# A change to a kernel

A Trainium2 kernel in raw Bass. Each change is traced through the code before it is run; then its result is given, and at the end why.

## The inputs

From the reference program:

~~~python
kernel_name = 'mk_gps_d1_gnn_r8_ed7cc2'
~~~

The reference program's inputs, by name, type and shape:

~~~text
x: float32 [6250, 256]
src: int32 [106250]
dst: int32 [106250]
L0_gnn_init_w1: float32 [2, 256, 128]
L0_gnn_w1: float32 [2, 128, 128]
L0_gnn_root_w1: float32 [2, 256, 128]
L0_gnn_b1: float32 [2, 128]
L0_gnn_init_w2: float32 [2, 128, 64]
L0_gnn_w2: float32 [2, 64, 64]
L0_gnn_root_w2: float32 [2, 128, 64]
L0_gnn_b2: float32 [2, 64]
L0_gnn_fc1_w: float32 [64, 128]
L0_gnn_fc1_b: float32 [128]
L0_gnn_fc2_w: float32 [128, 256]
L0_gnn_fc2_b: float32 [256]
L0_mix_wq: float32 [256, 256]
L0_mix_wk: float32 [256, 256]
L0_mix_wv: float32 [256, 256]
L0_mix_wo: float32 [256, 256]
L0_mix_bo: float32 [256]
L0_mix_ln_k_g: float32 [64]
L0_mix_ln_k_b: float32 [64]
L0_mix_ln_v_g: float32 [64]
L0_mix_ln_v_b: float32 [64]
L0_ffn_router_w1: float32 [256, 128]
L0_ffn_router_b1: float32 [128]
L0_ffn_router_w2: float32 [128, 6]
L0_ffn_router_b2: float32 [6]
L0_ffn_expert_w1: float32 [6, 256, 256]
L0_ffn_expert_b1: float32 [6, 256]
L0_ffn_expert_w2: float32 [6, 256, 256]
L0_ffn_expert_b2: float32 [6, 256]
L0_ffn_expert_w3: float32 [6, 256, 256]
L0_ffn_expert_b3: float32 [6, 256]
~~~

## The kernel

This version passes the check below. Parts that the changes do not touch are left out, as marked.

~~~python
from contextlib import ExitStack
import concourse.bass as bass
from concourse import mybir
ALU = mybir.AluOpType
ACT = mybir.ActivationFunctionType
X = mybir.AxisListType.X
F32 = mybir.dt.float32
F16 = mybir.dt.float16
I32 = mybir.dt.int32
DVE = mybir.EngineType.DVE
PE = mybir.EngineType.PE
P = 128
N = 6250
E = 106250
D = 256
TILES = -(-N // P)
NP = TILES * P
LAST = N - (TILES - 1) * P
WIN = 448
WINS = NP // WIN
# ... lines 21 to 25 left out
SUB = 7
CHUNKS = P * SUB
ROW = SUB * P
FULL = E // ROW
EMPTY = -(-E // P) + 1
BATCHES = TILES // SUB
NOWHERE = 8191
PIECES = 7
PT = TILES // PIECES
EPS = 1e-5
EXPERTS = 6
class Steps:
    def __init__(self, eng, sem, base=0):
        self.eng, self.sem, self.base, self.n = eng, sem, base, 0
    def done(self, ins):
        ins.then_inc(self.sem, 1)
        self.n += 1
    def settle(self):
        self.eng.wait_ge(self.sem, self.base + self.n)
    def then(self, ins):
        self.done(ins)
        self.settle()
def gps_layer(nc, a, out):
    def dram(name, shape, dt):
        return nc.dram_tensor(name, shape, dt, kind="Internal").ap()
    adj_d = dram("adj_d", (WINS, P, TILES * WIN), F16)
# ... lines 52 to 54 left out
    dinv_d = dram("dinv_d", (TILES, P), F32)
    xnT_d = dram("xnT_d", (P, 2 * NP), F32)
    root1_d = dram("root1_d", (P, 2 * NP), F32)
    with ExitStack() as whole:
        def sem(name):
            return whole.enter_context(nc.semaphore(name))
        def keep(name, shape, dt):
            return whole.enter_context(nc.sbuf_tensor(name, shape, dt))
        ident = keep("ident", [P, P], F32)
        dinv = keep("dinv", [P, TILES], F32)
# ... lines 65 to 68 left out
        with ExitStack() as ph:
            def sb(name, shape, dt):
                return ph.enter_context(nc.sbuf_tensor(name, shape, dt))
# ... lines 72 to 79 left out
            low = sb("low", [P, SUB], F32)
            high = sb("high", [P, SUB], F32)
# ... lines 82 to 97 left out
            with nc.Block() as block:
                @block.sync
                def _(sp):
                    sp.wait_ge(e_pad, 2)
                    for rows, flat in ((src_i, a["src"]), (dst_i, a["dst"])):
                        sp.dma_start(rows[0:FULL, :], flat[0:FULL * ROW].rearrange("(p x) -> p x", x=ROW)).then_inc(e_in, 16)
                        sp.dma_start(rows[FULL:FULL + 1, 0:E - FULL * ROW],
                                     flat[FULL * ROW:E].rearrange("(p x) -> p x", p=1)).then_inc(e_in, 16)
                    sp.wait_ge(e_low, 2)
                    sp.dma_start(chunk_lo_d[:, :], low[:, :]).then_inc(e_lowd, 16)
                    sp.dma_start(chunk_hi_d[:, :], high[:, :]).then_inc(e_lowd, 16)
                    sp.wait_ge(e_lowd, 32)
                    for to, of in ((low_b, chunk_lo_d), (high_b, chunk_hi_d)):
                        row = of.rearrange("p (o j) -> o (p j)", o=1)
                        sp.dma_start(to[:, :], row.broadcast_to([P, CHUNKS])).then_inc(e_lowb, 16)
                    sp.wait_ge(e_bnd, 1)
                    sp.dma_start(bounds_d[:, :], bounds_i[:, :]).then_inc(e_bndd, 16)
                    sp.wait_ge(e_bndd, 16)
                    sp.dma_start(bounds[:, :], bounds_d.rearrange("p (o j) -> o (p j)", o=1)[:, 0:GROUPS * 2]).then_inc(e_bndb, 16)
                    sp.wait_ge(e_bndb, 16)
                @block.gpsimd
                def _(pool):
                    nc.gpsimd.iota(g_first[:, :], [[G, SUB]], base=0, channel_multiplier=G * SUB, allow_small_or_imprecise_dtypes=True).then_inc(e_const, 1)
                    nc.gpsimd.iota(g_last[:, :], [[G, SUB]], base=G - 1, channel_multiplier=G * SUB, allow_small_or_imprecise_dtypes=True).then_inc(e_const, 1)
                    nc.gpsimd.iota(from_end[:, :], [[-1, CHUNKS]], base=EMPTY, channel_multiplier=0, allow_small_or_imprecise_dtypes=True).then_inc(e_const, 1)
                    nc.gpsimd.iota(from_start[:, :], [[1, CHUNKS]], base=1, channel_multiplier=0, allow_small_or_imprecise_dtypes=True).then_inc(e_const, 1)
                    nc.gpsimd.memset(ident[:, :], 0.0).then_inc(e_const, 1)
                    pool.wait_ge(e_const, 5)
                    nc.gpsimd.affine_select(out=ident[:, :], in_=ident[:, :], compare_op=ALU.not_equal, fill=1.0, base=0,
                                            pattern=[[-1, P]], channel_multiplier=1).then_inc(e_const, 1)
                @block.vector
                def _(dve):
# ... lines 130 to 141 left out
                    for i, (col, at) in enumerate(((key_col, 0), (key_col, 4), (lane_col, 0), (lane_col, 4))):
                        w = min(4, SUB - at)
                        dve.wait_ge(e_turn, i + 1)
                        to = col[:, :].rearrange("e (p j) -> e j p", j=SUB)[:, at:at + w, :]
# ... lines 146 to 158 left out
                def _(pe):
                    pe.wait_ge(e_const, 6)
                    pe.wait_ge(e_tab, 2)
                    for i, (rows, at) in enumerate(((key_f, 0), (key_f, 4), (lane_f, 0), (lane_f, 4))):
                        for j in range(at, min(at + 4, SUB)):
                            t = nc.tensor.transpose(turned[i][:, j - at, :], rows[:, j * P:(j + 1) * P], ident[:, :])
                        t.then_inc(e_turn, 1)
        with ExitStack() as ph:
            def sb(name, shape, dt):
                return ph.enter_context(nc.sbuf_tensor(name, shape, dt))
# ... lines 169 to 194 left out
            def group_bounds(engine, turn):
                _, v = nc.values_load_multi_w_load_instructions(
# ... lines 197 to 199 left out
            with nc.Block() as block:
                @block.gpsimd
                def _(pool):
                    nc.gpsimd.iota(iota_f[:, :], [[1, COLS]], base=0, channel_multiplier=0, allow_small_or_imprecise_dtypes=True).then_inc(b_const, 1)
                    nc.gpsimd.iota(g_base[:, :], [[COLS, GROUPS]], base=0, channel_multiplier=0, allow_small_or_imprecise_dtypes=True).then_inc(b_const, 1)
                    nc.gpsimd.memset(stage[:, 1, :, :], 0.0).then_inc(b_const, 1)
                @block.vector
                def _(dve):
# ... lines 208 to 253 left out
                def _(pe):
# ... lines 255 to 299 left out
                    with pe.Fori(0, TURNS) as t:
                        degrees(1, t * (TILES // TURNS)).then_inc(b_deg, 1)
                    pe.wait_ge(b_degout, WINS + 2)
# ... lines 303 to 306 left out
                    nc.tensor.transpose(dinvT_ps[0:TILES, :], dinv[:, :], ident[:, :]).then_inc(b_dT, 1)
                @block.scalar
                def _(act):
                    act.sem_inc(b_free, BANKS)
                    act.sem_inc(b_degout, 1)
                    def degrees_out(w):
                        act.wait_ge(b_deg, (w + 1) * TURNS)
                        nc.scalar.activation(deg_row[0:1, bass.ds(w * WIN, WIN)], deg_ps[0:1, :], ACT.Copy).then_inc(b_degout, 1)
                    act.wait_ge(b_const, 8)
                    with act.Fori(0, WINS // 2) as pair:
                        for buf in range(2):
                            w = pair * 2 + buf
                            act.wait_ge(b_stored[buf], pair * 16 + 16)
                            with act.Fori(0, TURNS) as t:
                                for u in range(GPI):
                                    g = (w * TURNS + t) * GPI + u
                                    act.wait_ge(b_used, g * 2 + (2 + RING))
                                    nc.scalar.activation(stage[:, buf, :, bass.ds((t * GPI + u) * G, G)],
                                                         group_ps[u % BANKS][:, :].rearrange("p (d h) -> p h d", d=G), ACT.Copy).then_inc(b_free, 1)
                            degrees_out(w)
                    degrees_out(WINS)
                    act.wait_ge(b_sq, 1)
                    nc.scalar.activation(dn[:, 2, :], dn[:, 1, :], ACT.Sqrt).then_inc(b_sq, 1)
                @block.sync
                def _(sp):
                    for stored in b_stored:
                        sp.sem_inc(stored, 16)
                    with sp.Fori(0, WINS // 2) as pair:
                        for buf in range(2):
                            w = pair * 2 + buf
                            row = sp.snap(w)
                            sp.wait_ge(b_free, (w + 1) * (WIN // G) + BANKS)
                            sp.dma_start(adj_d[bass.ds(row, 1), :, :].rearrange("o p x -> (o p) x"),
                                         stage[:, buf, :, :].rearrange("p h n -> p (h n)")).then_inc(b_stored[buf], 16)
                    for stored in b_stored:
                        sp.wait_ge(stored, 16 * (WINS // 2 + 1))
                    sp.wait_ge(b_dTs, 1)
                    sp.dma_start(dinv_d[:, :], dinvT[:, :]).then_inc(b_dd, 16)
# ... lines 345 to 358 stand in the diff
        def sb(name, shape, dt=F32):
            return ph.enter_context(nc.sbuf_tensor(name, shape, dt))
        x_all = split[:, :, :, :].rearrange("p j s c -> p (j s c)").bitcast(F32).rearrange("p (j f) -> p j f", f=D)
        xn = sb("xn", [P, SUB, D])
        stats = sb("stats", [P, TILES, 6])
        moments = sb("moments", [P, 2, TILES])
        var = sb("var", [P, TILES])
        inv = sb("inv", [P, TILES])
        root = sb("root", [P, TILES])
        rstd = sb("rstd", [P, TILES])
        shift = sb("shift", [P, TILES])
        tp = [ph.enter_context(nc.psum_tensor(f"n_tp{i}", [P, 2, P], F32)) for i in range(SUB)]
        n_pad, n_in, n_st, n_v, n_sq, n_xn, n_tp, n_out, n_store = (
            sem(n) for n in ("n_padded", "n_loaded", "n_stats", "n_steps", "n_roots", "n_normed", "n_turned", "n_copied", "n_stored"))
        with nc.Block() as block:
            @block.sync
            def _(sp):
                sp.wait_ge(n_pad, 1)
                sp.dma_start(x_all[:, 0:TILES - 1, :], a["x"][0:(TILES - 1) * P, :].rearrange("(j p) f -> p j f", p=P)).then_inc(n_in, 16)
                sp.dma_start(x_all[0:LAST, TILES - 1, :], a["x"][(TILES - 1) * P:N, :]).then_inc(n_in, 16)
                sp.wait_ge(n_out, TILES + SUB)
                sp.dma_start(xnT_d[:, :], xnT[:, :, :].rearrange("p k n -> p (k n)")).then_inc(n_store, 16)
                sp.wait_ge(n_store, 16)
            @block.vector
            def _(dve):
                nc.vector.memset(x_all[:, TILES - 1, :], 0.0).then_inc(n_pad, 1)
                dve.wait_ge(n_in, 32)
                with dve.Fori(0, BATCHES) as i:
                    for u in range(SUB):
                        nc.vector.bn_stats(stats[:, bass.ds(i * SUB + u, 1), :].rearrange("p o s -> p (o s)"),
                                           x_all[:, bass.ds(i * SUB + u, 1), :].rearrange("p o s -> p (o s)")).then_inc(n_st, 1)
                dve.wait_ge(n_st, TILES)
# ... lines 391 to 396 left out
                with dve.Fori(0, BATCHES) as i:
                    for u in range(SUB):
                        j = i * SUB + u
                        dve.wait_ge(n_tp, j + 1)
                        nc.vector.tensor_scalar(xn[:, u, :], x_all[:, bass.ds(j, 1), :].rearrange("p o s -> p (o s)"), rstd[:, bass.ds(j, 1)],
                                                shift[:, bass.ds(j, 1)], ALU.mult, ALU.add).then_inc(n_xn, 1)
            @block.tensor
            def _(pe):
                pe.sem_inc(n_tp, SUB)
                with pe.Fori(0, BATCHES) as i:
                    for u in range(SUB):
                        j = i * SUB + u
                        pe.wait_ge(n_xn, j + 1)
                        pe.wait_ge(n_out, j + 1)
                        nc.tensor.transpose(tp[u][:, 0, :], xn[:, u, 0:P], ident[:, :])
                        nc.tensor.transpose(tp[u][:, 1, :], xn[:, u, P:D], ident[:, :]).then_inc(n_tp, 1)
            @block.scalar
            def _(act):
                act.sem_inc(n_out, SUB)
                act.wait_ge(n_sq, 1)
                nc.scalar.activation(root[:, :], inv[:, :], ACT.Sqrt).then_inc(n_sq, 1)
                with act.Fori(0, BATCHES) as i:
                    for u in range(SUB):
                        j = i * SUB + u
                        act.wait_ge(n_tp, j + (SUB + 1))
                        nc.scalar.activation(xnT[:, :, bass.ds(j * P, P)], tp[u][:, :, :], ACT.Copy).then_inc(n_out, 1)
    with ExitStack() as ph:
        def sb(name, shape, dt=F32):
            return ph.enter_context(nc.sbuf_tensor(name, shape, dt))
# ... lines 426 to 442 left out
        kv_ps = [ph.enter_context(nc.psum_tensor(f"kv_ps{i}", [P, 2 * D], F32)) for i in range(2)]
        h_ps = [ph.enter_context(nc.psum_tensor(f"h_ps{i}", [P, D], F32)) for i in range(2)]
# ... lines 445 to 452 left out
        with nc.Block() as block:
            @block.sync
            def _(sp):
# ... lines 456 to 468 left out
                with sp.Fori(0, WINS // 2) as pair:
                    for b in range(2):
                        at = sp.snap((pair * 2 + b) * WIN)
# ... lines 472 to 476 left out
            def _(pool):
                def broad(t):
                    return t[:, :, :].rearrange("p h e -> p (h e)").unsqueeze(1).broadcast_to([P, SUB, 2 * D])
                pool.wait_ge(f_in, 16 * loads)
                with pool.Fori(0, BATCHES) as i:
                    for u in range(SUB):
                        j = i * SUB + u
                        pool.wait_ge(f_pr, j + 1)
                        nc.gpsimd.tensor_copy(xs[:, u, :, :], xnT[:, :, bass.ds(j * P, P)]).then_inc(f_xs, 1)
                    pool.wait_ge(f_v, (i + 1) * 9)
                    nc.gpsimd.tensor_tensor(kv[:, :, :], kv[:, :, :], broad(ln_g), ALU.mult).then_inc(f_p, 1)
                    pool.wait_ge(f_p, i * 2 + 1)
                    nc.gpsimd.tensor_tensor(kv[:, :, :], kv[:, :, :], broad(ln_b), ALU.add).then_inc(f_p, 1)
            @block.scalar
            def _(act):
# ... lines 492 to 522 left out
            def _(dve):
# ... lines 524 to 526 left out
                with dve.Fori(0, BATCHES) as i:
                    for u in range(SUB):
                        j = i * SUB + u
                        dve.wait_ge(f_pr, j + (SUB + 1))
                        hi = split[:, bass.ds(j, 1), 0, :].rearrange("p o c -> p (o c)")
                        lo = split[:, bass.ds(j, 1), 1, :].rearrange("p o c -> p (o c)")
# ... lines 533 to 537 left out
                    rows = kv[:, :, :].rearrange("p u (h e) -> p (u h) e", e=64)
# ... lines 539 to 553 left out
                dve.wait_ge(f_kv, BATCHES + 1)
# ... lines 555 to 561 left out
                for c in range(2):
                    dve.wait_ge(f_m, c + 3)
                    nc.vector.tensor_copy(mix[:, c, :], kv_ps[c][:, 0:D]).then_inc(f_mc, 1)
            @block.tensor
            def _(pe):
                pe.wait_ge(f_in, 16 * loads)
                pe.wait_ge(f_z, 2)
                for n in range(3):
                    for oc in range(2):
                        for kc in range(2):
                            if n < 2:
                                to = kv_ps[n][:, kc * D + oc * P:kc * D + (oc + 1) * P]
                            else:
                                to = h_ps[kc][:, oc * P:(oc + 1) * P]
# ... lines 576 to 579 left out
                pe.sem_inc(f_pr, SUB)
                pe.sem_inc(f_kv, 1)
                def products(base, count, last):
                    for u in range(count):
                        rows = LAST if last and u == count - 1 else P
# ... lines 585 to 588 left out
                def project(i):
                    for u in range(SUB):
                        j = i * SUB + u
                        pe.wait_ge(f_xs, j + 1)
                        pe.wait_ge(f_kc, j + 1)
                        pe.wait_ge(f_hf, j + 1)
                        for k in range(2):
                            nc.tensor.matmul(kv_ps[u % 2][:, :], xs[:, u, k, :], w_kvT[:, k, :], start=(k == 0), stop=(k == 1))
                        for k in range(2):
                            m = nc.tensor.matmul(h_ps[u % 2][:, :], xs[:, u, k, :], w_init[:, k, :, :].rearrange("p s g -> p (s g)"),
                                                 start=(k == 0), stop=(k == 1))
                        m.then_inc(f_pr, 1)
                with pe.Fori(0, BATCHES - 1) as i:
                    project(i)
                    pe.wait_ge(f_p, i * 2 + 2)
                    products(i, SUB, False)
                project(BATCHES - 1)
                pe.wait_ge(f_p, 2 * BATCHES)
                products(BATCHES - 1, SUB, True)
                with pe.Fori(0, WINS) as w:
                    for s in range(2):
                        pe.wait_ge(f_rc, w * 2 + (s + 1))
                        for k in range(2):
                            m = nc.tensor.matmul(r_ps[s][:, :], w_root[:, k, s, :], xnT[:, k, bass.ds(w * WIN, WIN)], start=(k == 0), stop=(k == 1))
                        m.then_inc(f_rt, 1)
                pe.wait_ge(f_mc, 4)
                for c in range(2):
                    nc.tensor.matmul(h_ps[c][:, :], bd[:, c, :], w_nat[:, 3, c, :], start=True, stop=True).then_inc(f_m, 1)
                pe.wait_ge(f_mc, 6)
                for d in range(2):
                    for c in range(2):
# ... lines 620 to 792 stand in the diff
    v.then(tt(diff, stats[:, :, 1], stats[:, :, 4], ALU.subtract))
    v.then(tt(var, stats[:, :, 2], stats[:, :, 5], ALU.add))
    v.then(tt(diff, diff, diff, ALU.mult))
    v.then(nc.vector.tensor_scalar(var, var, 1.0 / D, EPS, ALU.mult, ALU.add))
    v.then(nc.vector.scalar_tensor_tensor(var, diff, 0.25, var, ALU.mult, ALU.add))
def newton(nc, v, to, root, var):
    v.then(nc.vector.tensor_tensor(to, root, root, ALU.mult))
    v.then(nc.vector.scalar_tensor_tensor(to, to, -0.5, var, ALU.mult, ALU.mult))
    v.then(nc.vector.scalar_tensor_tensor(to, to, 1.5, root, ALU.add, ALU.mult))
def final(nc, a, out, sem, ident, mix, hidden, xnT_d):
    HB = 2
    EXP = EXPERTS
    with ExitStack() as ph:
        def sb(name, shape, dt=F32):
            return ph.enter_context(nc.sbuf_tensor(name, shape, dt))
        fc1 = sb("fc1", [P, P])
        fc1_b = sb("fc1_b", [P, 1])
        fc2 = sb("fc2", [P, D])
        bias = sb("bias", [P, 2, D])
        rw1 = sb("rw1", [P, 2, P])
        rb1 = sb("rb1", [P, 1])
# ... lines 814 to 841 left out
        w_full = [sem(f"wide_full{i}") for i in range(WIDE)]
        w_empty = [sem(f"wide_empty{i}") for i in range(WIDE)]
        s_full = [sem(f"slim_full{i}") for i in range(SLIM)]
        s_empty = [sem(f"slim_empty{i}") for i in range(SLIM)]
        l_in, l_xt, l_xT, l_pool, l_v, l_sq, l_xln, l_lg, l_ex, l_out, l_xfree, l_rw = (
            sem(n) for n in ("l_weights", "l_x_in", "l_xT_in", "l_pool", "l_steps", "l_roots", "l_normed", "l_logits", "l_exps",
# ... lines 848 to 864 left out
        def fill(pe, key, i):
            ps, full, empty, turn = bank_of(key, i)
            pe.wait_ge(empty, turn)
            return ps, full
        def take(eng, key, i):
            ps, full, empty, turn = bank_of(key, i)
            eng.wait_ge(full, turn)
            return ps, empty
        def drained(eng, key, i):
            _, _, empty, turn = bank_of(key, i)
# ... lines 875 to 877 left out
        with nc.Block() as block:
            @block.sync
            def _(sp):
# ... lines 881 to 898 left out
                def load(i, rows):
                    at = sp.snap(i * ROW) if i is not BATCHES - 1 else (BATCHES - 1) * ROW
# ... lines 901 to 905 left out
                def store(i, rows):
                    at = sp.snap(i * ROW) if i is not BATCHES - 1 else (BATCHES - 1) * ROW
# ... lines 908 to 920 left out
            def _(pool):
                nc.gpsimd.iota(iota6[:, :, :], [[0, SUB], [1, EXP]], base=-EXP, channel_multiplier=0, allow_small_or_imprecise_dtypes=True).then_inc(l_pool, 1)
            @block.scalar
            def _(act):
# ... lines 925 to 958 left out
            def _(dve):
# ... lines 960 to 967 left out
                with dve.Fori(0, BATCHES) as i:
# ... lines 969 to 979 left out
                    tt(x2[:, :, :], xt[:, :, :], bias[:, 0, :].unsqueeze(1).broadcast_to([P, SUB, D]), ALU.add).then_inc(l_xfree, 1)
                    dve.wait_ge(l_xfree, i + 2)
                    for u in range(SUB):
                        ps, empty = take(dve, ("rec", u), i)
                        tt(x2[:, u, :], x2[:, u, :], ps[:, 0:D], ALU.add).then_inc(empty, 1)
# ... lines 985 to 993 left out
                    for u in range(SUB):
                        nc.vector.tensor_scalar(xl[:, u, :], x2[:, u, :], m7[:, 3, u:u + 1], m7[:, 4, u:u + 1], ALU.mult, ALU.add).then_inc(l_xln, 1)
                    dve.wait_ge(l_xln, i * SUB + SUB)
                    ps, empty = take(dve, ("logit", 0), i)
                    tt(lg[:, :, :], ps[:, 0:SUB * EXP].rearrange("p (u e) -> p u e", e=EXP), rb2[:, :].unsqueeze(1).broadcast_to([P, SUB, EXP]), ALU.add).then_inc(empty, 1)
                    drained(dve, ("logit", 0), i)
                    v.then(red(m7[:, 5, :], lg[:, :, :], X, ALU.max))
                    tt(lg[:, :, :], lg[:, :, :], every(5), ALU.subtract).then_inc(l_lg, 1)
# ... lines 1002 to 1010 left out
                    tt(m7[:, 6, :], m7[:, 7, :], m7[:, 5, :], ALU.subtract).then_inc(l_lg, 1)
# ... lines 1012 to 1017 left out
                    tt(rw[:, :, :], one1[:, :, :], one2[:, :, :], ALU.add).then_inc(l_rw, 1)
                    dve.wait_ge(l_rw, i + 1)
                    for u in range(SUB):
                        ps, empty = take(dve, ("b3", u), i)
                        tt(x2[:, u, :], x2[:, u, :], ps[:, 0:D], ALU.add).then_inc(empty, 1)
                    for e in range(EXP):
                        for u in range(SUB):
                            drained(dve, ("b3", u) if e == 0 else ("3", e - 1, u), i)
                            ps, empty = take(dve, ("3", e, u), i)
                            nc.vector.scalar_tensor_tensor(x2[:, u, :], ps[:, 0:D], rw[:, u, e:e + 1], x2[:, u, :], ALU.mult, ALU.add).then_inc(empty, 1)
                    assert v.n == V, v.n
            @block.tensor
            def _(pe):
                pe.wait_ge(l_v, 3)
                with pe.Fori(0, BATCHES) as i:
                    mm = nc.tensor.matmul
                    def dense(n, e, weights, rows):
                        for hc in range(2):
                            for h in range(HB):
                                ps, full = fill(pe, (n, e, hc, h), i)
                                for c in range(2):
                                    if n == "2":
                                        drained(pe, ("1", e, c, h), i)
                                    m = mm(ps[:, :], weights[:, e, c, hc * P:(hc + 1) * P], rows[:, c, h * WIN:(h + 1) * WIN], start=(c == 0), stop=(c == 1))
                                m.then_inc(full, 1)
                    def last_layer(e):
                        for c in range(2):
                            for h in range(HB):
                                drained(pe, ("2", e, c, h), i)
                        for u in range(SUB):
                            ps, full = fill(pe, ("3", e, u), i)
                            for c in range(2):
                                m = mm(ps[:, 0:D], h2[:, c, u * P:(u + 1) * P], ew[2][:, e, c, :], start=(c == 0), stop=(c == 1))
# ... lines 1051 to 1057 stand in the diff
                    for u in range(SUB):
                        ps, full = fill(pe, ("rec", u), i)
                        q = slice(u * P, (u + 1) * P)
                        mm(ps[:, 0:D], dT[:, q], fc2[:, :], start=True, stop=False)
                        mm(ps[:, 0:D], xT[:, 0, q], mix[:, 0, :], start=False, stop=False)
                        mm(ps[:, 0:D], xT[:, 1, q], mix[:, 1, :], start=False, stop=True).then_inc(full, 1)
                    for u in range(SUB):
                        pe.wait_ge(l_xln, i * SUB + (u + 1))
                        ps, full = fill(pe, ("turn", u), i)
                        nc.tensor.transpose(ps[:, 0:P], xl[:, u, 0:P], ident[:, :])
                        nc.tensor.transpose(ps[:, P:D], xl[:, u, P:D], ident[:, :]).then_inc(full, 1)
                    for u in range(SUB - SLIM, SUB):
                        drained(pe, ("turn", u), i)
                    for h in range(HB):
                        ps, full = fill(pe, ("r", h), i)
                        for c in range(2):
                            m = mm(ps[:, :], rw1[:, c, :], xlT[:, c, h * WIN:(h + 1) * WIN], start=(c == 0), stop=(c == 1))
                        m.then_inc(full, 1)
                    for h in range(HB):
                        drained(pe, ("r", h), i)
                    ps, full = fill(pe, ("logit", 0), i)
                    for u in range(SUB):
                        m = mm(ps[:, u * EXP:(u + 1) * EXP], rhT[:, u * P:(u + 1) * P], rw2[:, :], start=True, stop=True)
                    m.then_inc(full, 1)
# ... lines 1082 to 1084 left out
                    for g in range(2):
                        ps, full = fill(pe, ("rwT", g), i)
                        for u in range(4 * g, min(4 * g + 4, SUB)):
                            m = nc.tensor.transpose(ps[0:EXP, (u - 4 * g) * P:(u - 4 * g + 1) * P], rw[:, u, :], ident[:, :])
                        m.then_inc(full, 1)
                    for g in range(2):
                        drained(pe, ("rwT", g), i)
                    for u in range(SUB):
                        ps, full = fill(pe, ("b3", u), i)
                        mm(ps[:, 0:D], rwT[:, u * P:(u + 1) * P], eb3[:, :], start=True, stop=True).then_inc(full, 1)
# ... lines 1095 to 1120 left out
~~~

## The check

Each version is built for the chip and then run in the instruction-level simulator with its race detector on. The run must end, and the outputs must be finite and agree with the reference within bounds. A version can fail by a data race, a semaphore race, a deadlock, NaN or inf, wrong values, a read of memory that it has not written, or a refusal by the build. The simulator fills memory that was never written with NaN and refuses most reads of bytes that still belong to an earlier tile. The race detector takes semaphore waits and drains, with what follows from them, as order. Queue order serves between TensorE's matmuls and transposes, except in the row-tile case below; on another engine it does not order a compute instruction's write after an earlier compute instruction's read, whatever the distance. It also counts as data races, when nothing orders them, two engines on one PSUM bank and 32-partition quadrant, reads included; two matmuls from different row tiles of one tiling mode into one bank and quadrant; and two Pool instructions in which different Q7 cores both read or both write the same 16 partitions, the cores being counted from each operand's start partition. A wait on an engine's compute instruction covers its earlier compute instructions. Most reads of SBUF or PSUM bytes last written under another tensor's name are refused, padding included.

## Change 1, to the kernel above

~~~diff
--- before.py
+++ after.py
@@ -345,14 +345,16 @@
                     sp.wait_ge(b_dd, 16)
         edges.close()
         rest(nc, a, out, sem, keep, ident, dinv, adj_d, dinv_d, xnT_d, root1_d)
+def words(t):
+    return t[:, :, :, :].rearrange("p j s c -> p (j s c)").bitcast(F32)
 def rest(nc, a, out, sem, keep, ident, dinv, adj_d, dinv_d, xnT_d, root1_d):
     def weights(name, shape):
         return keep(name, shape, F32)
     ready = sem("w_loaded")
     mix = keep("mix", [P, 2, D], F32)
-    hidden = keep("hidden", [P, 2, NP], F32)
-    front = ExitStack()
-    split = front.enter_context(nc.sbuf_tensor("split", [P, TILES, 2, D], F16))
+    split = keep("split", [P, TILES, 2, D], F16)
+    other = keep("other", [P, TILES, 2, D], F16)
+    hidden = words(other).rearrange("p (k n) -> p k n", k=2)
     normed = ExitStack()
     xnT = normed.enter_context(nc.sbuf_tensor("xnT", [P, 2, NP], F32))
     with ExitStack() as ph:
@@ -620,173 +622,178 @@
                         m = nc.tensor.matmul(kv_ps[d][:, 0:D], t1[:, c, d * P:(d + 1) * P], w_oT[:, c, :], start=(c == 0), stop=(c == 1))
                     m.then_inc(f_m, 1)
     normed.close()
-    dinv_b = front.enter_context(nc.sbuf_tensor("dinv_b", [P, NP], F32))
-    b_in = sem("dinv_b_in")
-    p_in = [sem(f"p_piece_in{i}") for i in range(PIECES)]
-    p_free = [sem(f"p_piece_used{i}") for i in range(PIECES)]
-    p_rin = [sem(f"p_root_in{i}") for i in range(2)]
-    p_accs = [sem(f"p_acc_read{i}") for i in range(2)]
-    p_vs = [sem(f"p_steps{i}") for i in range(2)]
-    q_st, q_pr, q_hi, q_lo = (sem(f"q_{n}") for n in ("staged", "projected", "high", "low"))
-    def propagate(name, blocks, root_tile, run, again):
-        streamed = root_tile is None
-        with ExitStack() as ph:
-            ring = ph.enter_context(nc.sbuf_tensor(f"{name}_ring", [P, PIECES, PT, WIN], F16))
-            rin = ph.enter_context(nc.sbuf_tensor(f"{name}_rin", [P, 2, 2, WIN], F32)) if streamed else None
-            tmp = ph.enter_context(nc.sbuf_tensor(f"{name}_tmp", [P, 2, WIN], F32))
-            acc = [[ph.enter_context(nc.psum_tensor(f"{name}_acc{b}{k}", [P, WIN], F32)) for k in range(blocks)] for b in range(2)]
-            p_acc, p_v = p_accs[blocks - 1], p_vs[blocks - 1]
-            windows = run * WINS
-            reads = again * WINS * blocks
-            with nc.Block() as block:
-                @block.sync
-                def _(sp):
-                    if run == 0:
-                        sp.dma_start(dinv_b[:, :], dinv_d.rearrange("h (o p) -> o (h p)", o=1).broadcast_to([P, NP])).then_inc(b_in, 16)
-                    with sp.Fori(0, WINS // 2) as pair:
+    passes(nc, a, sem, dinv, split, other, adj_d, dinv_d, root1_d)
+    final(nc, a, out, sem, ident, mix, words(split)[:, NP:2 * NP], xnT_d)
+def passes(nc, a, sem, dinv, split, other, adj_d, dinv_d, root1_d):
+    H = P // 2
+    PAIRS = WINS // 2
+    LATER = 2
+    SIDES = (split, other)
+    NAMES = ("a0", "a1", "a2", "b0", "b1", "b2")
+    BLOCKS = (2, 2, 2, 1, 1, 1)
+    TAKEN = (range(0, 3), range(3, SUB))
+    with ExitStack() as ph:
+        def sb(name, shape, dt=F32):
+            return ph.enter_context(nc.sbuf_tensor(name, shape, dt))
+        dinv_b = sb("dinv_b", [P, NP])
+        w_one = sb("w_one", [P, 2, P])
+        w_two0 = sb("w_two0", [P, P])
+        w_two = sb("w_two", [P, P])
+        w_rtwo = sb("w_rtwo", [P, P])
+        b_two = sb("b_two", [P, 1])
+        ring = sb("ring", [P, PIECES, PT, WIN], F16)
+        rin = sb("rin", [P, 2, 2, WIN])
+        tmp = sb("tmp", [P, 2, WIN])
+        hid = sb("hid", [P, 2, 2 * WIN])
+        acc = [[ph.enter_context(nc.psum_tensor(f"acc{b}{k}", [P, WIN], F32)) for k in range(2)] for b in range(2)]
+        PJ = 3
+        pj = [ph.enter_context(nc.psum_tensor(f"pj{i}", [P, 512], F32)) for i in range(PJ)]
+        r2 = ph.enter_context(nc.psum_tensor("r2", [P, 512], F32))
+        root_two = words(other)[:, NP:2 * NP]
+        latent = words(split)[:, NP:2 * NP]
+        c_z, c_in, c_w = sem("c_zeroed"), sem("c_loaded"), sem("c_weights")
+        b_in = sem("dinv_b_in")
+        p_in = [sem(f"p_piece_in{i}") for i in range(PIECES)]
+        p_free = [sem(f"p_piece_used{i}") for i in range(PIECES)]
+        p_rin = [sem(f"p_root_in{i}") for i in range(2)]
+        p_acc = [sem(f"p_acc_free{b}") for b in range(2)]
+        p_v, p_hid, q_pr, q_hi, q_lo, r_pr, r_cp = (
+            sem(n) for n in ("p_steps", "p_hidden", "q_projected", "q_high", "q_low", "r2_projected", "r2_copied"))
+        def half(t, buf):
+            if BLOCKS[t] == 2:
+                return SIDES[buf][:, :, :, :]
+            return SIDES[buf][:, :, :, :].rearrange("p j s c -> p (j s c)")[:, 0:TILES * D].rearrange("p (j s c) -> p j s c", j=TILES, s=2)
+        with nc.Block() as block:
+            @block.sync
+            def _(sp):
+                sp.dma_start(dinv_b[:, :], dinv_d.rearrange("h (o p) -> o (h p)", o=1).broadcast_to([P, NP])).then_inc(b_in, 16)
+                sp.dma_start(w_one[:, :, :], a["L0_gnn_w1"].rearrange("k f g -> f k g")).then_inc(c_in, 16)
+                sp.wait_ge(c_z, 1)
+                for k in range(2):
+                    q = slice(H * k, H * k + H)
+                    sp.dma_start(w_two0[:, q], a["L0_gnn_init_w2"][k]).then_inc(c_in, 16)
+                    sp.dma_start(w_rtwo[:, q], a["L0_gnn_root_w2"][k]).then_inc(c_in, 16)
+                    sp.dma_start(w_two[q, q], a["L0_gnn_w2"][k]).then_inc(c_in, 16)
+                    sp.dma_start(b_two[q, :], a["L0_gnn_b2"][k].rearrange("(g o) -> g o", o=1)).then_inc(c_in, 16)
+                for t in range(len(NAMES)):
+                    with sp.Fori(0, PAIRS) as pair:
                         for b in range(2):
                             w = sp.snap(pair * 2 + b)
-                            if streamed:
+                            if BLOCKS[t] == 2:
                                 at = sp.snap(w * WIN)
-                                sp.wait_ge(p_acc, pair * 4 + (reads + 2 * b + 2))
+                                sp.wait_ge(p_acc[b], pair + (t * PAIRS + 1))
                                 sp.dma_start(rin[:, b, :, :], root1_d.rearrange("p (k n) -> p k n", k=2)[:, :, bass.ds(at, WIN)]).then_inc(p_rin[b], 16)
                             for i in range(PIECES):
-                                sp.wait_ge(p_free[i], pair * 2 + (windows + b + 1))
+                                sp.wait_ge(p_free[i], pair * 2 + (t * WINS + b + 1))
                                 sp.dma_start(ring[:, i, :, :].rearrange("p t n -> p (t n)"),
                                              adj_d[bass.ds(w, 1), :, i * PT * WIN:(i + 1) * PT * WIN].rearrange("o p x -> (o p) x")).then_inc(p_in[i], 16)
-                @block.tensor
-                def _(pe):
-                    if run == 0:
-                        for s in p_free:
-                            pe.sem_inc(s, 1)
-                    with pe.Fori(0, WINS // 2) as pair:
+            @block.scalar
+            def _(act):
+                act.sem_inc(r_cp, 1)
+                act.wait_ge(c_in, 16 * 9)
+                with act.Fori(0, PAIRS) as pair:
+                    for b in range(2):
+                        act.wait_ge(r_pr, pair * 2 + (b + 1))
+                        nc.scalar.activation(root_two[:, bass.ds((pair * 2 + b) * WIN, WIN)], r2[:, 0:WIN], ACT.Identity, bias=b_two[:, :]).then_inc(r_cp, 1)
+            @block.tensor
+            def _(pe):
+                for s in p_free + p_acc:
+                    pe.sem_inc(s, 1)
+                pe.sem_inc(q_lo, PJ)
+                pe.wait_ge(c_w, 2)
+                def project(t, pair, b):
+                    pe.wait_ge(p_hid, pair * 2 + (t * WINS + b + 1))
+                    for u in TAKEN[b]:
+                        at = slice(u * P, (u + 1) * P)
+                        ps = pj[u % PJ]
+                        pe.wait_ge(q_lo, pair * SUB + (t * TILES + u + 1))
+                        if t < 2:
+                            for k in range(2):
+                                m = nc.tensor.matmul(ps[:, k * P:(k + 1) * P], hid[:, k, at], w_one[:, k, :], start=True, stop=True)
+                        elif t == 2:
+                            for k in range(2):
+                                m = nc.tensor.matmul(ps[:, 0:P], hid[:, k, at], w_two0[:, :], start=(k == 0), stop=(k == 1))
+                        else:
+                            m = nc.tensor.matmul(ps[:, 0:P], hid[:, 0, at], w_two[:, :], start=True, stop=True)
+                        m.then_inc(q_pr, 1)
+                    if t == 2:
+                        pe.wait_ge(r_cp, pair * 2 + (b + 1))
+                        for k in range(2):
+                            m = nc.tensor.matmul(r2[:, 0:WIN], w_rtwo[:, :], hid[:, k, b * WIN:(b + 1) * WIN], start=(k == 0), stop=(k == 1))
+                        m.then_inc(r_pr, 1)
+                def window(t, pair, b, opening):
+                    src = half(t, t % 2)
+                    pe.wait_ge(p_acc[b], pair + (t * PAIRS + 1))
+                    for i in range(PIECES):
+                        if i == LATER:
+                            if b == 1:
+                                project(t, pair, 0)
+                            elif not opening:
+                                project(t, pair - 1, 1)
+                            elif t > 0:
+                                project(t - 1, PAIRS - 1, 1)
+                        if opening and b == 0 and t > 0 and i == PIECES - 1:
+                            pe.wait_ge(q_lo, PJ + t * TILES)
+                        pe.wait_ge(p_in[i], pair * 32 + 16 * (t * WINS + b + 1))
+                        for r in range(PT):
+                            h = i * PT + r
+                            for k in range(BLOCKS[t]):
+                                for part in range(2):
+                                    m = nc.tensor.matmul(acc[b][k][:, :], src[:, h, part, k * P:(k + 1) * P], ring[:, i, r, :],
+                                                         start=(h == 0 and part == 0), stop=(h == TILES - 1 and part == 1))
+                        m.then_inc(p_free[i], 1)
+                for t in range(len(NAMES)):
+                    if t > 0:
+                        pe.wait_ge(q_lo, PJ + (t - 1) * TILES + (PIECES - 1) * PT)
+                    for b in range(2):
+                        window(t, 0, b, True)
+                    with pe.Fori(1, PAIRS) as pair:
                         for b in range(2):
-                            pe.wait_ge(p_acc, pair * (2 * blocks) + (reads + (b + 1) * blocks))
-                            for i in range(PIECES):
-                                pe.wait_ge(p_in[i], pair * 32 + 16 * (windows + b + 1))
-                                for t in range(PT):
-                                    h = i * PT + t
-                                    for k in range(blocks):
-                                        for part in range(2):
-                                            m = nc.tensor.matmul(acc[b][k][:, :], split[:, h, part, k * P:(k + 1) * P], ring[:, i, t, :],
-                                                                 start=(h == 0 and part == 0), stop=(h == TILES - 1 and part == 1))
-                                m.then_inc(p_free[i], 1)
-                @block.vector
-                def _(dve):
-                    if again == 0:
-                        dve.sem_inc(p_acc, 2 * blocks)
-                    dve.wait_ge(b_in, 16)
-                    with dve.Fori(0, WINS // 2) as pair:
-                        v = Steps(dve, p_v, pair * (4 * blocks) + 2 * reads)
+                            window(t, pair, b, False)
+            @block.vector
+            def _(dve):
+                nc.vector.memset(w_two[:, :], 0.0).then_inc(c_z, 1)
+                dve.wait_ge(c_in, 16 * 9)
+                nc.vector.tensor_scalar(w_two0[:, :], w_two0[:, :], 0.5, None, ALU.mult).then_inc(c_w, 1)
+                nc.vector.tensor_scalar(w_rtwo[:, :], w_rtwo[:, :], 0.5, None, ALU.mult).then_inc(c_w, 1)
+                dve.wait_ge(b_in, 16)
+                def rows(t, pair, b):
+                    to = half(t + 1, (t + 1) % 2)
+                    width = BLOCKS[t + 1] * P
+                    for u in TAKEN[b]:
+                        j = pair * SUB + u
+                        dve.wait_ge(q_pr, j + (t * TILES + 1))
+                        hi = to[:, bass.ds(j, 1), 0, 0:width].rearrange("p o c -> p (o c)")
+                        lo = to[:, bass.ds(j, 1), 1, 0:width].rearrange("p o c -> p (o c)")
+                        ps = pj[u % PJ]
+                        nc.vector.tensor_scalar(hi, ps[:, 0:width], dinv[:, bass.ds(j, 1)], None, ALU.mult).then_inc(q_hi, 1)
+                        dve.wait_ge(q_hi, j + (t * TILES + 1))
+                        nc.vector.scalar_tensor_tensor(lo, ps[:, 0:width], dinv[:, bass.ds(j, 1)], hi, ALU.mult, ALU.subtract).then_inc(q_lo, 1)
+                for t in range(len(NAMES)):
+                    K = BLOCKS[t]
+                    done = 2 * WINS * sum(BLOCKS[:t])
+                    with dve.Fori(0, PAIRS) as pair:
+                        v = Steps(dve, p_v, pair * (4 * K) + done)
                         for b in range(2):
                             w = pair * 2 + b
-                            dve.wait_ge(p_free[PIECES - 1], w + (windows + 2))
-                            if streamed:
-                                dve.wait_ge(p_rin[b], pair * 16 + 16 * (again * (WINS // 2) + 1))
-                            for k in range(blocks):
-                                one = tmp[:, (b * blocks + k) % 2, :]
+                            dve.wait_ge(p_free[PIECES - 1], w + (t * WINS + 2))
+                            if K == 2:
+                                dve.wait_ge(p_rin[b], pair * 16 + 16 * (t * PAIRS + 1))
+                            elif t == 3:
+                                dve.wait_ge(r_cp, w + 2)
+                            for k in range(K):
+                                one = tmp[:, (b * K + k) % 2, :]
                                 v.then(nc.vector.tensor_tensor(one, acc[b][k][:, :], dinv_b[:, bass.ds(w * WIN, WIN)], ALU.mult))
-                                add = rin[:, b, k, :] if streamed else root_tile[:, bass.ds(w * WIN, WIN)]
+                                add = rin[:, b, k, :] if K == 2 else root_two[:, bass.ds(w * WIN, WIN)]
                                 v.then(nc.vector.tensor_tensor(one, one, add, ALU.add))
-                                nc.vector.tensor_scalar(hidden[:, k, bass.ds(w * WIN, WIN)], one, 0.0, None, ALU.max).then_inc(p_acc, 1)
-    def project(name, width, terms, run):
-        stacks = 1 + max(t[0] for t in terms)
-        with ExitStack() as ph:
-            hs = ph.enter_context(nc.sbuf_tensor(f"{name}_hs", [P, SUB, 2, P], F32))
-            ps = [ph.enter_context(nc.psum_tensor(f"{name}_ps{i}", [P, D], F32)) for i in range(SUB)]
-            tiles = run * TILES
-            with nc.Block() as block:
-                @block.gpsimd
-                def _(pool):
-                    with pool.Fori(0, BATCHES) as i:
-                        for u in range(SUB):
-                            j = i * SUB + u
-                            pool.wait_ge(q_pr, j + (tiles + 1))
-                            nc.gpsimd.tensor_copy(hs[:, u, 0:stacks, :], hidden[:, 0:stacks, bass.ds(j * P, P)]).then_inc(q_st, 1)
-                @block.tensor
-                def _(pe):
-                    if run == 0:
-                        pe.sem_inc(q_pr, SUB)
-                    with pe.Fori(0, BATCHES) as i:
-                        for u in range(SUB):
-                            j = i * SUB + u
-                            pe.wait_ge(q_st, j + (tiles + 1))
-                            pe.wait_ge(q_lo, j + (tiles + 1))
-                            for k, w, at, stop, start in terms:
-                                m = nc.tensor.matmul(ps[u][:, at:at + P], hs[:, u, k, :], w, start=start, stop=stop)
-                            m.then_inc(q_pr, 1)
-                @block.vector
-                def _(dve):
-                    if run == 0:
-                        dve.sem_inc(q_lo, SUB)
-                    with dve.Fori(0, BATCHES) as i:
-                        for u in range(SUB):
-                            j = i * SUB + u
-                            dve.wait_ge(q_pr, j + (tiles + SUB + 1))
-                            hi = split[:, bass.ds(j, 1), 0, 0:width].rearrange("p o c -> p (o c)")
-                            lo = split[:, bass.ds(j, 1), 1, 0:width].rearrange("p o c -> p (o c)")
-                            nc.vector.tensor_scalar(hi, ps[u][:, 0:width], dinv[:, bass.ds(j, 1)], None, ALU.mult).then_inc(q_hi, 1)
-                            dve.wait_ge(q_hi, j + (tiles + 1))
-                            nc.vector.scalar_tensor_tensor(lo, ps[u][:, 0:width], dinv[:, bass.ds(j, 1)], hi, ALU.mult, ALU.subtract).then_inc(q_lo, 1)
-    conv = ExitStack()
-    w_one = conv.enter_context(nc.sbuf_tensor("w_one", [P, 2, P], F32))
-    w_two0 = conv.enter_context(nc.sbuf_tensor("w_two0", [P, P], F32))
-    w_two = conv.enter_context(nc.sbuf_tensor("w_two", [P, P], F32))
-    w_rtwo = conv.enter_context(nc.sbuf_tensor("w_rtwo", [P, P], F32))
-    b_two = conv.enter_context(nc.sbuf_tensor("b_two", [P, 1], F32))
-    H = P // 2
-    c_z, c_in = sem("c_zeroed"), sem("c_loaded")
-    with nc.Block() as block:
-        @block.sync
-        def _(sp):
-            sp.dma_start(w_one[:, :, :], a["L0_gnn_w1"].rearrange("k f g -> f k g")).then_inc(c_in, 16)
-            sp.wait_ge(c_z, 1)
-            for k in range(2):
-                q = slice(H * k, H * k + H)
-                sp.dma_start(w_two0[:, q], a["L0_gnn_init_w2"][k]).then_inc(c_in, 16)
-                sp.dma_start(w_rtwo[:, q], a["L0_gnn_root_w2"][k]).then_inc(c_in, 16)
-                sp.dma_start(w_two[q, q], a["L0_gnn_w2"][k]).then_inc(c_in, 16)
-                sp.dma_start(b_two[q, :], a["L0_gnn_b2"][k].rearrange("(g o) -> g o", o=1)).then_inc(c_in, 16)
-            sp.wait_ge(c_in, 16 * 9)
-        @block.vector
-        def _(dve):
-            nc.vector.memset(w_two[:, :], 0.0).then_inc(c_z, 1)
-            dve.wait_ge(c_in, 16 * 9)
-            nc.vector.tensor_scalar(w_two0[:, :], w_two0[:, :], 0.5, None, ALU.mult).then_inc(c_z, 1)
-            nc.vector.tensor_scalar(w_rtwo[:, :], w_rtwo[:, :], 0.5, None, ALU.mult).then_inc(c_z, 1)
-            dve.wait_ge(c_z, 3)
-    propagate("a0", 2, None, 0, 0)
-    for t in (1, 2):
-        project(f"a{t}p", D, [(0, w_one[:, 0, :], 0, True, True), (1, w_one[:, 1, :], P, True, True)], t - 1)
-        propagate(f"a{t}", 2, None, t, t)
-    with nc.sbuf_tensor("root_two", [P, NP], F32) as root_two:
-        with ExitStack() as ph:
-            r2 = [ph.enter_context(nc.psum_tensor(f"r2_ps{i}", [P, WIN], F32)) for i in range(2)]
-            r_pr, r_cp = sem("r2_projected"), sem("r2_copied")
-            with nc.Block() as block:
-                @block.tensor
-                def _(pe):
-                    with pe.Fori(0, WINS // 2) as pair:
-                        for b in range(2):
-                            pe.wait_ge(r_cp, pair * 2 + (b + 1))
-                            for k in range(2):
-                                m = nc.tensor.matmul(r2[b][:, :], w_rtwo[:, :], hidden[:, k, bass.ds((pair * 2 + b) * WIN, WIN)], start=(k == 0), stop=(k == 1))
-                            m.then_inc(r_pr, 1)
-                @block.scalar
-                def _(act):
-                    act.sem_inc(r_cp, 2)
-                    with act.Fori(0, WINS // 2) as pair:
-                        for b in range(2):
-                            act.wait_ge(r_pr, pair * 2 + (b + 1))
-                            nc.scalar.activation(root_two[:, bass.ds((pair * 2 + b) * WIN, WIN)], r2[b][:, :], ACT.Identity, bias=b_two[:, :]).then_inc(r_cp, 1)
-        project("b0p", P, [(0, w_two0[:, :], 0, False, True), (1, w_two0[:, :], 0, True, False)], 2)
-        propagate("b0", 1, root_two, 3, 0)
-        for t in (1, 2):
-            project(f"b{t}p", P, [(0, w_two[:, :], 0, True, True)], 2 + t)
-            propagate(f"b{t}", 1, root_two, 3 + t, t)
-    conv.close()
-    front.close()
-    final(nc, a, out, sem, ident, mix, hidden, xnT_d)
+                                if t < len(NAMES) - 1:
+                                    m = nc.vector.tensor_scalar(hid[:, k, b * WIN:(b + 1) * WIN], one, 0.0, None, ALU.max)
+                                else:
+                                    m = nc.vector.tensor_scalar(latent[:, bass.ds(w * WIN, WIN)], one, 0.0, None, ALU.max)
+                            m.then_inc(p_hid, 1)
+                            dve.sem_inc(p_acc[b], 1)
+                            if t < len(NAMES) - 1:
+                                rows(t, pair, b)
 def row_moments(nc, v, twice_mean, var, diff, stats):
     tt = nc.vector.tensor_tensor
     v.then(tt(twice_mean, stats[:, :, 1], stats[:, :, 4], ALU.add))
@@ -1051,7 +1058,7 @@
                             m.then_inc(full, 1)
                     for h in range(HB):
                         ps, full = fill(pe, ("d", h), i)
-                        mm(ps[:, :], fc1[:, :], hidden[:, 0, bass.ds(i * ROW + h * WIN, WIN)], start=True, stop=True).then_inc(full, 1)
+                        mm(ps[:, :], fc1[:, :], hidden[:, bass.ds(i * ROW + h * WIN, WIN)], start=True, stop=True).then_inc(full, 1)
                     pe.wait_ge(l_xT, i * 16 + 16)
                     for h in range(HB):
                         drained(pe, ("d", h), i)
~~~

### Trace

1. The hunks, in the diff's order.
   - Hunk 1 adds `words`. `split` and a new `other` become kept tensors (50176 bytes per partition each), and `hidden` becomes a float32 view of `other`.
   - Hunk 2 removes `propagate`, `project`, the weight block and the separate root block, and adds one block, `passes`. SBUF: `dinv_b`, weights, `ring`, `rin`, `tmp`, `hid`. PSUM: four `acc`, three `pj`, one `r2`. Semaphores: `p_acc[b]`, `p_hid`, `q_pr`, `q_hi`, `q_lo`, `r_pr`, `r_cp`, `c_z`, `c_in`, `c_w`, `b_in`, `p_rin[b]`, `p_v` and the piece semaphores.
   - Hunk 3 gives `final` a two-dimensional `hidden`, the upper half of `split`.

2. Views. `words(other)` has 49*2*256/2 = 12544 floats, which is 2*6272, so `(k n)` with k=2 fits. A one-block `half` takes the first 49*256 = 12544 fp16, bytes 0 to 25087. `[:, NP:2*NP]` takes bytes 25088 to 50175. These are disjoint, and each view keeps its parent tensor's name. In `final`, `hidden[:, bass.ds(...)]` matches the 2-D view.

3. Space.
   - In `passes`: 100352 + 25088 + 1024 + 1536 + 43904 + 7168 + 3584 + 7168, about 189.8 KB before small tensors.
   - The old `b0` peak held hidden, split, `dinv_b`, ring, `tmp`, weights and `root_two`: about 200.6 KB. The new block is smaller.
   - In `final`, 50176 more bytes now stay live. Its allocations are partly left out (lines 814 to 841), so no total can be formed there.
   - PSUM is 4 + 3 + 1 = 8 banks.

4. Buffer turns. Pass t reads `SIDES[t % 2]` and writes the other side.
   - Does DVE in pass 1 overwrite `split` while pass 0 still reads it? `dve.wait_ge(q_pr, j + (t * TILES + 1))` waits on a projection that PE issues after all of pass 0's matmuls, so the reads are covered.
   - Pass 2 writes the lower half of `other` while ACT writes `root_two` in its upper half, both after pass 1's reads. Passes 3 to 5 touch only lower halves, except `latent` in the upper half of `split`, last read in pass 2.

5. `acc` and `rin` release. `dve.sem_inc(p_acc[b], 1)` is not attached to an engine instruction. The Trainium skill's PSUM page warns that such an increment may fire before earlier engine work completes. Is `acc` still being read then? Both the read of `acc` and the read of `rin` go through `v.then`, which waits on `p_v` before going on. Only the `max` into `hid` (in pass 5, into `latent`) can be in flight, and it touches neither, so the release holds. The base `pair * (4 * K) + done` agrees: 2 windows * K blocks * 2 steps is 4K, and 14 windows give 28K per pass.

6. `tmp` and `hid` reuse.
   - The `max` reads `tmp`. For t below 5, `rows` waits on `q_pr`, PE having waited on `p_hid`, so the read is finished before the next window. In pass 5 the other slot's `v.then` waits on a later DVE instruction, which covers it.
   - `hid` columns 384 to 447 are read by row 3 in `project(..., 1)`. `rows(t, pair, 1)` waits for that projection before the next pair's write.
   - The `r2` matmuls come after the `q_pr` increments, but the next write to the same half follows a later `q_pr` wait, which covers them.

7. `pj` slots. `pj[u % PJ]` gives banks 0, 1, 2, 0, 1, 2, 0 and then 0 again for the next pair. Row 7 waits for `q_lo >= 8`, which only proves rows 0 to 4 drained, while row 6 used bank 0. Is that a collision? `project(t, 1, 0)` first waits for `p_hid >= 3 + 14t`. That increment sits on a DVE instruction after `rows(t, 0, 1)`, so row 6 is drained. The suspicion closes on the `p_hid` wait.

8. Pass boundaries, t = 1.
   - PE waits for `q_lo >= 3 + 42`: rows 0 to 41 of pass 0, the tiles of pieces 0 to 5.
   - At `i == LATER`, `project(0, 6, 1)` makes rows 45 to 48. Piece 6 waits for 3 + 49 = 52, all rows.
   - DVE can supply this, since `p_free[6]` of the last window has already come. No cycle here.

9. DMA and ACT counts. `c_in` is 1 + 8 = 9 transfers, matching 16 * 9. `p_in` per window is 16, `pair * 32 + 16 * (t * WINS + b + 1)`. `r_cp` starts at 1; PE waits for w+1 and DVE in pass 3 for w+2. PE's initial `p_acc` and `q_lo` increments precede any of DVE's, which need PE work first. These agree.

10. The last pass, t = 5. DVE runs `rows` only under `if t < len(NAMES) - 1`, so pass 5 adds nothing to `q_lo`. What does PE do?
   - `window` holds `if b == 1: project(t, pair, 0)` and `elif not opening: project(t, pair - 1, 1)`, with no test of t against the last pass. `project` has none either: its `else` branch serves every t above 2.
   - `q_lo` ends pass 4 at 3 + 5*49 = 248.
   - `window(5, 0, 1)` calls `project(5, 0, 0)`. The `p_hid >= 71` wait is met, since DVE increments `p_hid` in pass 5 too. Rows u = 0, 1, 2 wait for 246, 247 and 248, all met.
   - `window(5, 1, 0)`, the first trip of the PE loop with pair = 1, calls `project(5, 0, 1)`. `p_hid >= 72` is met. Row u = 3 waits for `q_lo >= 0*7 + 245 + 3 + 1 = 249`. The value is 248.
   - The only incrementers of `q_lo` in the printed code are PE's opening 3 and `rows`. No further increment comes.

11. What waits behind it. PE stops after pieces 0 and 1 of window (5, 1, 0). DVE finishes windows 0 and 1 of pass 5, then waits on `p_free[6]` for window 2. SP waits on `p_free` and never finishes its loop. The block never ends, so `final` is not reached.

12. Weighing. Slot reuse in `pj`, the detached `p_acc` increment and the two-sided buffers all close. The unseen allocations of `final` leave a small chance of a space refusal at build. The wait for 249 against a ceiling of 248 is independent of schedule and data, and no race or bad read was found before it. The forecast is a hang on the tensor engine in the sixth pass.

Verdict before the run: it deadlocks (chance of passing: 4 in 100).

### Result

The version deadlocked.

~~~text
DeadlockException: Deadlock detected!
simulate(): machine quiescent with 9 timeline(s) still parked — deadlock:
  The program has branches, so an instruction said to be still to come may never run.
  Core 0: PE is stuck at I-7959 (Matmult, kernel.py:717): q_low (Sem183) is 248 and must be >= 249. Everything found on this core that adds to it has run; DVE I-9365 (TensorScalarPtr, kernel.py:771) is the last in program order.
  Core 0: PL is stuck at I-9448 (EventSemaphore, just before kernel.py:929): barrier_Pool_Activation_PE_DVE_SP_gather (Sem96) is 1 and must be >= 4. PE I-9441 (Drain) would add 1, but comes 186 instructions after I-7959, where PE is stuck; 6 more instructions would add to it.
  Core 0: ACT is stuck at I-9440 (EventSemaphore): barrier_Pool_Activation_PE_DVE_SP_release (Sem97) is 0 and must be >= 1. PL I-9449 (EventSemaphore, just before kernel.py:929) would add 4, but comes 1 instruction after I-9448, where PL is stuck; 1 more instruction would add to it.
  Core 0: SP is stuck at I-11044 (FusedRegOps, just before kernel.py:688): p_piece_used2 (Sem170) is 73 and must be >= 74. PE I-7986 (Matmult, kernel.py:742) would add 1, but comes 20 instructions after I-7959, where PE is stuck; 1 more instruction would add to it.
  Core 0: DVE is stuck at I-11191 (FusedRegOps, just before kernel.py:786): p_piece_used6 (Sem174) is 73 and must be >= 74. PE I-8046 (Matmult, kernel.py:742) would add 1, but comes 76 instructions after I-7959, where PE is stuck; 1 more instruction would add to it.
~~~

## Trying a fix

Step 10 found this fault. The stuck PE Matmult waits for `q_low` to reach 249 at row u = 3 of `project(5, 0, 1)`, while the value stays at 248, because `rows` is skipped in the last pass. PE's projections need the same limit.

~~~diff
--- before.py
+++ after.py
@@ -703,4 +703,6 @@
                 pe.wait_ge(c_w, 2)
                 def project(t, pair, b):
+                    if t == len(NAMES) - 1:
+                        return
                     pe.wait_ge(p_hid, pair * 2 + (t * WINS + b + 1))
                     for u in TAKEN[b]:
~~~

Pass 5 then emits no projection, while its opening window still calls `project(4, PAIRS - 1, 1)`, which brings `q_lo` to exactly the 248 that piece 6 awaits. `p_free` and `p_acc` counts are untouched. The build already reached simulation, so the space in `final` is settled. What remains is a second fault in the unrun later windows or in `final`: `latent` replaces bytes of `split` last read in pass 2, and each earlier reader is ordered before it. Chance of passing: 90 in 100.

The patched version passed the check.

The run confirms the early `return`: the version ends, `final` included, with outputs within bounds; no chip ran it. It is a cure, since no remaining wait is loosened and only projections whose results nobody used are gone, with their own waits. No overlap and no part of the change is given up. DVE still raises `p_hid` in pass 5, and no projection waits for those counts: `project(4, PAIRS - 1, 1)`, which PE issues there, waits for one that pass 4 raised. That is surplus, not a fault. The forecast's space and ordering doubts did not come true.

## Why change 1 failed

A wait for at least a count must be reachable by the increments that exist. The rule follows from the code itself. A chip would hang too (not run); the Trainium skill's page on debugging hangs names unsatisfiable semaphore waits as a cause. Before the change, one call of the old `project` emitted the Pool, PE and DVE sides together and was made only between two `propagate` calls, so no engine could project after the last pass without its partners.

The trace in hindsight. Step 10 decided it, and step 11's stop after pieces 0 and 1 is borne out. One sentence of step 4 is false: passes 3 to 5 do not touch only lower halves apart from `latent`. DVE also reads `root_two` in the upper half of `other`, through `add`, and ACT's last write there follows the `project(2, PAIRS - 1, 1)` that PE issues in pass 3. The wait `dve.wait_ge(r_cp, w + 2)` orders that write before the reads, so step 4's closure stands. The first result shows that the build accepted the kernel, which settles the space doubt of step 3, resting there on left-out lines of `final`. The closures of steps 4 to 7 hold by the printed waits. The failing run stopped in pass 5; the patched version went on through `final` and passed.

To carry over. When separate blocks are fused into one loop over passes and one engine's work is guarded out of the last pass, check that no other engine still waits for the increments that the guard removes. Where a semaphore only counts up, its final total must be at least the largest value waited for; an increment that no wait needs does no harm to that count.
